# Software-pipelined rank and lookup stage of the two edge sorts (TensorE, VectorE and ScalarE trip order)

A Trainium2 kernel in raw Bass, reviewed for correctness before it was run.

## The reference

~~~python
import numpy as np
import jax
import jax.numpy as jnp
def _softmax(x, axis=-1):
    return jax.nn.softmax(x, axis=axis)
def _gelu(x):
    return jax.nn.gelu(x, approximate=True)
def _silu(x):
    return jax.nn.silu(x)
def _sigmoid(x):
    return jax.nn.sigmoid(x)
def _layernorm(x, axis=-1, eps=1e-05):
    m = jnp.mean(x, axis=axis, keepdims=True)
    v = jnp.var(x, axis=axis, keepdims=True)
    return (x - m) / jnp.sqrt(v + eps)
def _scatter_add(tgt, idx, src, axis=0):
    return tgt.at[idx].add(src)
def _segment_sum(src, seg, n):
    return jax.ops.segment_sum(src, seg, n)
kernel_name = 'mk_gnn_resnorm_d2_gnn_r32_113548'
def setup_inputs(seed: int=0):
    np.random.seed(seed)
    _w = jnp.asarray
    def _rec_inputs():
        import jax
        import jax.numpy as jnp
        _gk = jax.random.key(seed)
        x = -6.415e-05 + 1 * jax.random.normal(jax.random.fold_in(_gk, 1), (10000, 512), jnp.float32)
        src = jax.random.randint(jax.random.fold_in(_gk, 2), (10000,), 0, 10000, jnp.int32)
        dst = jax.random.randint(jax.random.fold_in(_gk, 3), (10000,), 0, 10000, jnp.int32)
        _o = jnp.argsort(dst, stable=True)
        src = src[_o]
        dst = dst[_o]
        return (x, src, dst)
    x, src, dst = _rec_inputs()
    def _L0_gnn_setup():
        import jax, jax.numpy as jnp
        import numpy as np
        N = 625
        E = 250000
        B = 128
        Fin = 512
        Fqk = 512
        Fv = 512
        H = 8
        key = jax.random.key(seed)
        k1, k2, k3, k4 = jax.random.split(key, 4)
        x = jax.random.normal(k1, (N, Fin), dtype=jnp.float32)
        batch = jnp.sort(jax.random.randint(k2, (N,), 0, B)).astype(jnp.int32)
        ei = jax.random.randint(k3, (2, E), 0, N).astype(jnp.int32)
        W = jax.random.normal(k4, (Fin, 2 * Fqk + Fv), dtype=jnp.float32) / np.sqrt(Fin).astype(np.float32)
        return {'x': x, 'batch': batch, 'ei': ei, 'W': W}
    _L0_gnn_all = _L0_gnn_setup()
    _L0_gnn_in = {k: v for k, v in _L0_gnn_all.items() if k in ('W',)}
    del _L0_gnn_all
    def _L1_gnn_setup():
        import jax, jax.numpy as jnp
        import numpy as np
        B = 32
        MAXN = 64
        HEADS = 8
        DH = 64
        M = 256
        D = 512
        EPS = 1e-05
        KEPS = 1e-06
        def _batchnorm(x, g, b):
            mu = jnp.mean(x, axis=0)
            var = jnp.mean((x - mu) ** 2, axis=0)
            return (x - mu) * jax.lax.rsqrt(var + EPS) * g + b
        def _forward(x, batch, edge_index, norm1_g, norm1_b, norm2_g, norm2_b, W_conv, b_conv, Wq, Wk, Wv, Wo, proj):
            N = x.shape[0]
            E = edge_index.shape[1]
            h = x
            xn = _batchnorm(x, norm1_g, norm1_b)
            msg = xn[edge_index[0]]
            agg = jax.ops.segment_sum(msg, edge_index[1], num_segments=N)
            deg = jax.ops.segment_sum(jnp.ones((E,), x.dtype), edge_index[1], num_segments=N)
            agg = agg / jnp.maximum(deg, 1.0)[:, None]
            conv_out = jax.nn.relu(agg @ W_conv + b_conv)
            counts = jax.ops.segment_sum(jnp.ones((N,), jnp.int32), batch, num_segments=B)
            offsets = jnp.concatenate([jnp.zeros((1,), jnp.int32), jnp.cumsum(counts)[:-1]])
            pos = jnp.arange(N, dtype=jnp.int32) - offsets[batch]
            h_dense = jnp.zeros((B, MAXN, D), x.dtype).at[batch, pos].set(h)
            mask = jnp.zeros((B, MAXN), bool).at[batch, pos].set(True)
            def heads(t, W):
                return (t @ W).reshape(B, MAXN, HEADS, DH).transpose(0, 2, 1, 3)
            q, k, v = (heads(h_dense, Wq), heads(h_dense, Wk), heads(h_dense, Wv))
            scale = DH ** (-0.25)
            def phi(t, is_query):
                t = t * scale
                u = jnp.einsum('bhnd,md->bhnm', t, proj)
                diag = 0.5 * jnp.sum(t * t, axis=-1, keepdims=True)
                if is_query:
                    m_ = jnp.max(u, axis=-1, keepdims=True)
                else:
                    m_ = jnp.max(u, axis=(-2, -1), keepdims=True)
                return jnp.exp(u - diag - jax.lax.stop_gradient(m_)) / np.sqrt(M) + KEPS
            qf = phi(q, True)
            kf = phi(k, False) * mask[:, None, :, None]
            vm = v * mask[:, None, :, None]
            kv = jnp.einsum('bhnm,bhnd->bhmd', kf, vm)
            z = 1.0 / (jnp.einsum('bhnm,bhm->bhn', qf, kf.sum(axis=2)) + KEPS)
            attn = jnp.einsum('bhnm,bhmd->bhnd', qf, kv) * z[..., None]
            attn = attn.transpose(0, 2, 1, 3).reshape(B, MAXN, D) @ Wo
            h_attn = attn[batch, pos]
            return _batchnorm(conv_out + h_attn + h, norm2_g, norm2_b)
        key = jax.random.key(seed)
        ks = jax.random.split(key, 10)
        sizes = 1024 + np.arange(B) * 131 % 1025
        N = int(sizes.sum())
        E = N * 8
        batch = jnp.asarray(np.repeat(np.arange(B), sizes), dtype=jnp.int32)
        edge_index = jax.random.randint(ks[0], (2, E), 0, N, dtype=jnp.int32)
        s = 1.0 / np.sqrt(D)
        return {'x': jax.random.normal(ks[1], (N, D), jnp.float32), 'batch': batch, 'edge_index': edge_index, 'norm1_g': jnp.ones((D,), jnp.float32), 'norm1_b': jnp.zeros((D,), jnp.float32), 'norm2_g': jnp.ones((D,), jnp.float32), 'norm2_b': jnp.zeros((D,), jnp.float32), 'W_conv': jax.random.normal(ks[2], (D, D), jnp.float32) * s, 'b_conv': jnp.zeros((D,), jnp.float32), 'Wq': jax.random.normal(ks[3], (D, D), jnp.float32) * s, 'Wk': jax.random.normal(ks[4], (D, D), jnp.float32) * s, 'Wv': jax.random.normal(ks[5], (D, D), jnp.float32) * s, 'Wo': jax.random.normal(ks[6], (D, D), jnp.float32) * s, 'proj': jax.random.normal(ks[7], (M, DH), jnp.float32)}
    _L1_gnn_all = _L1_gnn_setup()
    _L1_gnn_in = {k: v for k, v in _L1_gnn_all.items() if k in ('norm1_g', 'norm1_b', 'norm2_g', 'norm2_b', 'W_conv', 'b_conv', 'Wq', 'Wk', 'Wv', 'Wo', 'proj')}
    del _L1_gnn_all
    return {'x': x, 'src': src, 'dst': dst, 'L0_gnn_W': _L0_gnn_in['W'], 'L1_gnn_norm1_g': _L1_gnn_in['norm1_g'], 'L1_gnn_norm1_b': _L1_gnn_in['norm1_b'], 'L1_gnn_norm2_g': _L1_gnn_in['norm2_g'], 'L1_gnn_norm2_b': _L1_gnn_in['norm2_b'], 'L1_gnn_W_conv': _L1_gnn_in['W_conv'], 'L1_gnn_b_conv': _L1_gnn_in['b_conv'], 'L1_gnn_Wq': _L1_gnn_in['Wq'], 'L1_gnn_Wk': _L1_gnn_in['Wk'], 'L1_gnn_Wv': _L1_gnn_in['Wv'], 'L1_gnn_Wo': _L1_gnn_in['Wo'], 'L1_gnn_proj': _L1_gnn_in['proj']}
def reference(x, src, dst, L0_gnn_W, L1_gnn_norm1_g, L1_gnn_norm1_b, L1_gnn_norm2_g, L1_gnn_norm2_b, L1_gnn_W_conv, L1_gnn_b_conv, L1_gnn_Wq, L1_gnn_Wk, L1_gnn_Wv, L1_gnn_Wo, L1_gnn_proj):
    import jax
    import jax.numpy as jnp
    def _L0_gnn_ref(x, batch, ei, W):
        import jax, jax.numpy as jnp
        import numpy as np
        N = 625
        E = 250000
        B = 128
        Fin = 512
        Fqk = 512
        Fv = 512
        H = 8
        src, dest = (ei[0], ei[1])
        n = x.shape[0]
        Fh = Fqk // H
        Fhv = Fv // H
        scaling = float(Fh) ** (-0.5)
        qkv = x @ W
        q, k, v = jnp.split(qkv, [Fqk, 2 * Fqk], axis=-1)
        q = (q * scaling).reshape(n, H, Fh)
        k = k.reshape(n, H, Fh)
        v = v.reshape(n, H, Fhv)
        qs = q[src]
        ks = k[dest]
        vs = v[dest]
        aw = jnp.einsum('ehf,ehf->eh', qs, ks)
        m = jax.ops.segment_max(aw, src, num_segments=n)
        e = jnp.exp(aw - m[src])
        denom = jax.ops.segment_sum(e, src, num_segments=n)
        alpha = e / denom[src]
        out = jax.ops.segment_sum(alpha[:, :, None] * vs, src, num_segments=n)
        return out.reshape(n, Fv)
    def _L1_gnn_ref(x, batch, edge_index, norm1_g, norm1_b, norm2_g, norm2_b, W_conv, b_conv, Wq, Wk, Wv, Wo, proj):
        import jax, jax.numpy as jnp
        import numpy as np
        B = 32
        MAXN = 64
        HEADS = 8
        DH = 64
        M = 256
        D = 512
        EPS = 1e-05
        KEPS = 1e-06
        def _batchnorm(x, g, b):
            mu = jnp.mean(x, axis=0)
            var = jnp.mean((x - mu) ** 2, axis=0)
            return (x - mu) * jax.lax.rsqrt(var + EPS) * g + b
        def _forward(x, batch, edge_index, norm1_g, norm1_b, norm2_g, norm2_b, W_conv, b_conv, Wq, Wk, Wv, Wo, proj):
            N = x.shape[0]
            E = edge_index.shape[1]
            h = x
            xn = _batchnorm(x, norm1_g, norm1_b)
            msg = xn[edge_index[0]]
            agg = jax.ops.segment_sum(msg, edge_index[1], num_segments=N)
            deg = jax.ops.segment_sum(jnp.ones((E,), x.dtype), edge_index[1], num_segments=N)
            agg = agg / jnp.maximum(deg, 1.0)[:, None]
            conv_out = jax.nn.relu(agg @ W_conv + b_conv)
            counts = jax.ops.segment_sum(jnp.ones((N,), jnp.int32), batch, num_segments=B)
            offsets = jnp.concatenate([jnp.zeros((1,), jnp.int32), jnp.cumsum(counts)[:-1]])
            pos = jnp.arange(N, dtype=jnp.int32) - offsets[batch]
            h_dense = jnp.zeros((B, MAXN, D), x.dtype).at[batch, pos].set(h)
            mask = jnp.zeros((B, MAXN), bool).at[batch, pos].set(True)
            def heads(t, W):
                return (t @ W).reshape(B, MAXN, HEADS, DH).transpose(0, 2, 1, 3)
            q, k, v = (heads(h_dense, Wq), heads(h_dense, Wk), heads(h_dense, Wv))
            scale = DH ** (-0.25)
            def phi(t, is_query):
                t = t * scale
                u = jnp.einsum('bhnd,md->bhnm', t, proj)
                diag = 0.5 * jnp.sum(t * t, axis=-1, keepdims=True)
                if is_query:
                    m_ = jnp.max(u, axis=-1, keepdims=True)
                else:
                    m_ = jnp.max(u, axis=(-2, -1), keepdims=True)
                return jnp.exp(u - diag - jax.lax.stop_gradient(m_)) / np.sqrt(M) + KEPS
            qf = phi(q, True)
            kf = phi(k, False) * mask[:, None, :, None]
            vm = v * mask[:, None, :, None]
            kv = jnp.einsum('bhnm,bhnd->bhmd', kf, vm)
            z = 1.0 / (jnp.einsum('bhnm,bhm->bhn', qf, kf.sum(axis=2)) + KEPS)
            attn = jnp.einsum('bhnm,bhmd->bhnd', qf, kv) * z[..., None]
            attn = attn.transpose(0, 2, 1, 3).reshape(B, MAXN, D) @ Wo
            h_attn = attn[batch, pos]
            return _batchnorm(conv_out + h_attn + h, norm2_g, norm2_b)
        return _forward(x, batch, edge_index, norm1_g, norm1_b, norm2_g, norm2_b, W_conv, b_conv, Wq, Wk, Wv, Wo, proj)
    edge_index = jnp.stack([src, dst])
    batch0 = jnp.zeros((10000,), jnp.int32)
    x = _layernorm(x + _L0_gnn_ref(x, batch0, edge_index, L0_gnn_W), axis=-1)
    x = _layernorm(x + _L1_gnn_ref(x, batch0, edge_index, L1_gnn_norm1_g, L1_gnn_norm1_b, L1_gnn_norm2_g, L1_gnn_norm2_b, L1_gnn_W_conv, L1_gnn_b_conv, L1_gnn_Wq, L1_gnn_Wk, L1_gnn_Wv, L1_gnn_Wo, L1_gnn_proj), axis=-1)
    return x
_drawn_inputs = setup_inputs
def setup_inputs(seed=0):
    import zlib
    import numpy as np
    out = dict(_drawn_inputs(seed))
    spreads = {'L1_gnn_norm1_g': (1.0, 0.2),
     'L1_gnn_norm1_b': (0.0, 0.359),
     'L1_gnn_norm2_g': (1.0, 0.2),
     'L1_gnn_norm2_b': (0.0, 0.1),
     'L1_gnn_b_conv': (0.0, 0.452)}
    factors = {'L1_gnn_Wq': 8.0, 'L1_gnn_Wk': 8.0, 'L1_gnn_Wv': 8.0, 'L1_gnn_Wo': 8.0, 'L1_gnn_proj': 8.0}
    for name, (base, spread) in spreads.items():
        noise = np.random.default_rng([zlib.crc32(name.encode()), seed]).standard_normal(out[name].shape)
        drawn = base * np.exp(spread * noise) if base else spread * noise
        out[name] = jnp.asarray(drawn.astype(out[name].dtype))
    for name, factor in factors.items():
        out[name] = (out[name] * factor).astype(out[name].dtype)
    return out
~~~

## The kernel before

This version passed the check below.

Parts that the change does not touch are left out, as marked.

~~~python
from contextlib import ExitStack
import concourse.bass as bass
from concourse import mybir
F32 = mybir.dt.float32
F32R = mybir.dt.float32r
BF16 = mybir.dt.bfloat16
I32 = mybir.dt.int32
U32 = mybir.dt.uint32
ALU = mybir.AluOpType
ACT = mybir.ActivationFunctionType
AX = mybir.AxisListType
N = 10000
E = 10000
D = 512
H = 8
DH = D // H
KC = D // 128
ROWS = 125
T = N // ROWS
SLOTS = ROWS + 1
NEVER = 16384
BIG = 1e30
ROUND = 12582912.0
LN_EPS = 1e-5
BN_EPS = 1e-5
KEPS = 1e-6
MAXN = 64
M = 256
ds = bass.ds
class Semaphores:
# ... lines 31 to 33 left out
    def take(self, name):
        s = self.own.enter_context(self.nc.semaphore(name))
        self.numbers.append(s.num)
        return s
    def clear(self):
        numbers = sorted(self.numbers)
        with self.nc.Block() as block:
            @block.gpsimd
            def _(pool):
# ... lines 43 to 49 left out
def lasting_constants(nc, ctx):
    c = Buffers()
    c.ident = ctx.enter_context(nc.sbuf_tensor("ident", [128, 128], F32))
    c.ones = ctx.enter_context(nc.sbuf_tensor("ones", [128, 128], F32))
    c.ln_eps = ctx.enter_context(nc.sbuf_tensor("ln_eps", [128, 1], F32))
    c.pool_dma = lambda name: ctx.enter_context(nc.semaphore(name))
    return c
def make_constants(nc, ctx, c):
    def sb(name, shape, dt=F32):
        return ctx.enter_context(nc.sbuf_tensor(name, shape, dt))
# ... lines 60 to 77 left out
    ramps = semaphores.take("ramps_made")
    with nc.Block() as block:
        @block.gpsimd
        def _(pool):
            g = nc.gpsimd
            g.iota(c.ramp_i[:, :], [[1, 128]], base=0, channel_multiplier=0).then_inc(ramps, 1)
            g.iota(c.row_i[:, :], [[0, 1]], base=0, channel_multiplier=1).then_inc(ramps, 1)
            g.iota(c.node_i[:, :], [[ROWS, T]], base=0, channel_multiplier=1).then_inc(ramps, 1)
            pool.wait_ge(cleared, 7)
            for mat, size, base in ((c.ident, 128, 0), (c.shift, SLOTS, -1)):
                g.affine_select(out=mat[0:size, 0:size], in_=mat[0:size, 0:size], compare_op=ALU.not_equal,
                                fill=1.0, base=-base, pattern=[[-1, size]], channel_multiplier=1).then_inc(made, 1)
            g.affine_select(out=c.keep[:, :], in_=c.keep[:, :], compare_op=ALU.not_equal, fill=1.0,
                            base=0, pattern=[[-1, SLOTS]], channel_multiplier=1).then_inc(made, 1)
            g.affine_select(out=c.before[:, :], in_=c.ones[:, :], compare_op=ALU.is_gt, fill=0.0,
                            base=0, pattern=[[-1, 128]], channel_multiplier=1).then_inc(made, 1)
            g.affine_select(out=c.upper[:, :], in_=c.ones[:, :], compare_op=ALU.is_gt, fill=0.0,
                            base=0, pattern=[[1, 128]], channel_multiplier=-1).then_inc(made, 1)
            g.affine_select(out=c.wrap[:, :], in_=c.wrap[:, :], compare_op=ALU.not_equal, fill=1.0,
                            base=-(ROWS * 128 + 1), pattern=[[1, SLOTS]], channel_multiplier=128).then_inc(made, 1)
            g.affine_select(out=c.lift[:, :], in_=c.lift[:, :], compare_op=ALU.not_equal, fill=1.0,
                            base=-128, pattern=[[1, SLOTS]], channel_multiplier=128).then_inc(made, 1)
        @block.vector
        def _(dve):
            v = nc.vector
            for mat in (c.ident, c.shift, c.keep, c.wrap, c.lift, c.zeros):
                v.memset(mat[:, :], 0.0).then_inc(cleared, 1)
            v.memset(c.ones[:, :], 1.0).then_inc(cleared, 1)
            v.memset(c.ln_eps[:, :], LN_EPS)
            dve.wait_ge(ramps, 3)
            v.tensor_copy(c.ramp[:, :], c.ramp_i[:, :])
            v.tensor_copy(c.row[:, :], c.row_i[:, :])
            v.tensor_copy(c.node[:, :], c.node_i[:, :])
            dve.wait_ge(made, 7)
            v.memset(c.keep[0:1, 0:1], 0.0)
            v.memset(c.shift[0:1, 0:2], 0.0)
            v.tensor_copy(c.ident_16[:, :], c.ident[:, :])
            v.tensor_scalar(c.tile_step[:, :], c.ident[:, :], float(ROWS), None, ALU.mult)
            v.tensor_scalar(c.minus_row[:, :], c.row_i[:, :], -1.0, None, ALU.mult)
def pairs(eng, body):
    assert (T // 2 - 1) % 3 == 0
    body(0)
    with eng.Fori(0, (T // 2 - 1) // 3) as i:
        for k in range(3):
            body(3 * i + (1 + k))
def divide(v, dve, link, out, x, rows):
    link(v.tensor_scalar(out[0:rows, :], x[0:rows, :], -62.0, 1.0 / ROWS, ALU.add, ALU.mult))
    link(v.tensor_scalar(out[0:rows, :], out[0:rows, :], ROUND, None, ALU.add))
    link(v.tensor_scalar(out[0:rows, :], out[0:rows, :], -ROUND, None, ALU.add))
def edge_tables(nc, ctx, tag, brief):
    o = Buffers()
    def keep(name, shape, dt=F32):
        return ctx.enter_context(nc.sbuf_tensor(f"{tag}_{name}", shape, dt))
    def only_full(*a):
        return None if brief else keep(*a)
    o.key_row = only_full("key_row", [SLOTS, T], U32)
    o.val_row = keep("val_row", [SLOTS, T], U32)
    o.first_row = only_full("first_row", [SLOTS, T], U32)
    o.first = only_full("first", [SLOTS, T])
    o.key_in = keep("key_in", [SLOTS, T])
    o.key_out = keep("key_out", [SLOTS, T])
    o.cut = only_full("cut", [SLOTS, T])
    o.empty = only_full("empty", [ROWS, T])
    o.empty_row = only_full("empty_row", [SLOTS, T], U32)
    o.has = keep("has", [ROWS, T])
    o.inverse = keep("inverse", [SLOTS, T])
    o.sum_row = keep("sum_row", [SLOTS, T], U32)
    return o
def sort_buffers(nc, own, semaphores, tag, o, key_d, val_d):
    j = Buffers()
    j.o, j.key_d, j.val_d = o, key_d, val_d
    def sb(name, shape, dt=F32):
        return own.enter_context(nc.sbuf_tensor(f"{tag}_{name}", shape, dt))
    def pb(name, rows):
        return [own.enter_context(nc.psum_tensor(f"{tag}_{name}{u}", [rows, 512], F32)) for u in range(2)]
    def sem(name):
        return semaphores.take(f"{tag}_{name}")
    def two(make, name, *a):
        return [make(f"{name}{u}", *a) for u in range(2)]
    j.key_i = sb("key_i", [ROWS, T], I32)
    j.val_i = sb("val_i", [ROWS, T], I32)
    j.digits = sb("digits", [ROWS, T, 2])
    j.key, j.key_tile, j.key_slot, j.key1, j.val1, j.rank, j.start, j.pos, j.pos_tile, j.pos_slot, j.node_cnt, \
        j.empty = (sb(m, [ROWS, T]) for m in (
            "key", "key_tile", "key_slot", "key1", "val1", "rank", "start", "pos", "pos_tile", "pos_slot",
            "node_cnt", "no_edge"))
# ... lines 164 to 180 left out
    j.loaded, j.chain, j.digits_ready, j.base_asked, j.base_ready, j.starts_ready, j.pos_ready, j.sorted_ready, \
        j.sorted_kept, j.edges_ready = (sem(m) for m in (
            "loaded", "chain", "digits_ready", "base_asked", "base_ready", "starts_ready", "pos_ready",
            "sorted_ready", "sorted_kept", "edges_ready"))
    j.hot_ready, j.hist_ready, j.hist_kept, j.column_ready, j.rows_ready, j.far_ready, j.hot_t_ready, j.ranked, \
        j.look_ready, j.looked, j.placed, j.payload_ready, j.payload_used = (two(sem, m) for m in (
            "hot_ready", "hist_ready", "hist_kept", "column_ready", "rows_ready", "far_ready", "hot_t_ready",
            "ranked", "look_ready", "looked", "placed", "payload_ready", "payload_used"))
    return j
def sort_edges(nc, c, jobs):
    with ExitStack() as own:
# ... lines 192 to 194 left out
        with nc.Block() as block:
# ... lines 196 to 201 left out
            def _(dve):
# ... lines 203 to 208 left out
                    return link
                for j in jobs:
                    j.links, j.link = 0, linked(j)
                for j in jobs:
                    link = j.link
                    dve.wait_ge(j.loaded, 32)
                    v.tensor_copy(j.key[:, :], j.key_i[:, :])
                    link(v.tensor_copy(j.val1[:, :], j.val_i[:, :]))
                    v.tensor_scalar(j.key1[:, :], j.key[:, :], 1.0, None, ALU.add)
                    link(v.tensor_scalar(j.val1[:, :], j.val1[:, :], 1.0, None, ALU.add))
                    divide(v, dve, link, j.key_tile, j.key, ROWS)
                    link(v.scalar_tensor_tensor(j.key_slot[:, :], j.key_tile[:, :], -float(ROWS), j.key[:, :],
                                                ALU.mult, ALU.add))
                    v.tensor_copy(j.digits[:, :, 0], j.key_tile[:, :])
                    v.tensor_copy(j.digits[:, :, 1], j.key_slot[:, :]).then_inc(j.digits_ready, 1)
                for j in jobs:
                    dve.wait_ge(j.digits_ready, 1)
                def one_hot(i):
                    for j, u in lanes:
                        dve.wait_ge(j.hist_ready[u], i)
                        v.tensor_scalar(j.slot_hot[u][:, :], c.ramp[0:ROWS, 0:ROWS],
                                        j.key_slot[:, ds(2 * i + u, 1)], None, ALU.is_equal)
                        v.tensor_scalar(j.tile_hot[u][:, :], c.ramp[0:ROWS, 0:T],
                                        j.key_tile[:, ds(2 * i + u, 1)], None,
                                        ALU.is_equal).then_inc(j.hot_ready[u], 1)
                pairs(dve, one_hot)
                for j in jobs:
                    for u in range(2):
                        dve.wait_ge(j.hist_kept[u], T // 2)
                    counts, summed = (m[:, :, :].rearrange("p a t -> p (a t)") for m in (j.counts, j.summed))
                    j.link(v.tensor_tensor_scan(summed, counts, counts, 0.0, ALU.add, ALU.bypass))
                    v.memset(j.ks[:, :], 0.0).then_inc(j.base_asked, 1)
                for j in jobs:
                    link = j.link
                    counts, summed = (m[:, :, :].rearrange("p a t -> p (a t)") for m in (j.counts, j.summed))
                    dve.wait_ge(j.base_ready, 1)
                    link(v.tensor_copy(j.base[:, :], j.edge_p[0:ROWS, 0:1]))
                    link(v.tensor_scalar(j.node_cnt[:, :], j.summed[:, :, T - 1], j.base[:, :], None, ALU.add))
                    v.scalar_tensor_tensor(counts, summed, j.base[:, :], counts,
                                           ALU.add, ALU.subtract).then_inc(j.starts_ready, 1)
                def place_edges(i):
                    for j, u in lanes:
                        dve.wait_ge(j.far_ready[u], i + 1)
                        dve.wait_ge(j.ranked[u], i)
                        v.scalar_tensor_tensor(j.junk[u][:, :], j.rows_p[u][0:ROWS, 0:ROWS],
                                               j.key[:, ds(2 * i + u, 1)],
                                               c.before[0:ROWS, 0:ROWS], ALU.is_equal, ALU.mult,
                                               accum_out=j.rank[:, ds(2 * i + u, 1)]).then_inc(j.ranked[u], 1)
                    for j, u in lanes:
                        dve.wait_ge(j.looked[u], i)
                        dve.wait_ge(j.look_ready[u], i + 1)
                        v.scalar_tensor_tensor(j.junk2[u][:, :], c.ramp[0:ROWS, 0:T],
                                               j.key_tile[:, ds(2 * i + u, 1)], j.look[u][0:ROWS, 0:T],
                                               ALU.is_equal, ALU.mult,
                                               accum_out=j.start[:, ds(2 * i + u, 1)]).then_inc(j.looked[u], 1)
                pairs(dve, place_edges)
                for j in jobs:
                    link = j.link
                    for u in range(2):
                        dve.wait_ge(j.looked[u], T // 2)
                        dve.wait_ge(j.ranked[u], T // 2)
                    link(v.tensor_tensor(j.pos[:, :], j.start[:, :], j.rank[:, :], ALU.add))
                    divide(v, dve, link, j.pos_tile, j.pos, ROWS)
                    link(v.scalar_tensor_tensor(j.pos_slot[:, :], j.pos_tile[:, :], -float(ROWS), j.pos[:, :],
                                                ALU.mult, ALU.add))
                    v.tensor_scalar(j.pos_slot[:, :], j.pos_slot[:, :], 1.0, None, ALU.add).then_inc(j.pos_ready, 1)
                for j in jobs:
                    dve.wait_ge(j.pos_ready, 1)
                def permute(i):
                    for j, u in lanes:
                        dve.wait_ge(j.payload_used[u], i)
                        v.tensor_scalar(j.out_hot[u][:, :], c.ramp[0:ROWS, 0:SLOTS], j.pos_slot[:, ds(2 * i + u, 1)],
                                        None, ALU.is_equal)
                        dve.wait_ge(j.payload_ready[u], i)
                        v.tensor_scalar(j.place_hot[u][:, :], c.ramp[0:ROWS, 0:T], j.pos_tile[:, ds(2 * i + u, 1)],
                                        None, ALU.is_equal).then_inc(j.placed[u], 1)
                pairs(dve, permute)
                for j in jobs:
                    link, o = j.link, j.o
                    dve.wait_ge(j.starts_ready, 1)
                    link(v.tensor_tensor(j.node_cnt[:, :], j.node_cnt[:, :], j.counts[:, :, 0], ALU.subtract))
                    link(v.tensor_scalar(o.has[:, :], j.node_cnt[:, :], 1.0, None, ALU.min))
                    link(v.tensor_scalar(j.empty[:, :], o.has[:, :], -1.0, 1.0, ALU.mult, ALU.add))
                    link(v.tensor_scalar(j.tmp[0:ROWS, :], j.node_cnt[:, :], 1.0, None, ALU.max))
                    link(v.memset(o.inverse[:, :], 0.0))
                    link(v.reciprocal(j.tmp[0:ROWS, :], j.tmp[0:ROWS, :]))
                    link(v.tensor_tensor(o.inverse[0:ROWS, :], j.tmp[0:ROWS, :], o.has[:, :], ALU.mult))
                    link(v.memset(j.tmp_i[:, :], NEVER))
                    if o.empty_row is not None:
                        v.tensor_copy(o.empty[:, :], j.empty[:, :])
                        link(v.scalar_tensor_tensor(j.tmp_i[0:ROWS, :], o.has[:, :], float(NEVER), c.node[:, :],
                                                    ALU.mult, ALU.add))
                        link(v.tensor_copy(o.empty_row[:, :], j.tmp_i[:, :]))
                    link(v.tensor_copy(j.start[:, :], j.counts[:, :, 0]))
                    divide(v, dve, link, j.rank, j.start, ROWS)
                    link(v.scalar_tensor_tensor(j.start[:, :], j.start[:, :], 1.0, j.rank[:, :], ALU.add, ALU.add))
# ... lines 305 to 313 left out
                for j in jobs:
                    link, o = j.link, j.o
                    link(v.tensor_copy(j.vs[:, :], j.sorted_p[:, T:2 * T]))
                    link(v.tensor_scalar(j.tmp[:, :], j.vs[:, :], -1.0, 0.0, ALU.add, ALU.max))
                    link(v.tensor_copy(j.tmp_i[:, :], j.tmp[:, :]))
                    link(v.tensor_copy(o.val_row[:, :], j.tmp_i[:, :]))
                    dve.wait_ge(j.sorted_kept, 1)
                    link(v.tensor_scalar(j.tmp[:, :], j.ks[:, 1:T + 1], -1.0, 0.0, ALU.add, ALU.max))
                    link(v.tensor_copy(j.tmp_i[:, :], j.tmp[:, :]))
                    if o.key_row is not None:
                        link(v.tensor_copy(o.key_row[:, :], j.tmp_i[:, :]))
                    dve.wait_ge(j.edges_ready, 1)
                    v.tensor_copy(o.key_in[:, :], j.edge_p[:, T:2 * T])
                    v.tensor_copy(o.key_out[:, :], j.edge_p[:, 2 * T:3 * T])
                    if o.first is not None:
                        link(v.tensor_tensor(j.same[:, :], j.ks[:, 1:T + 1], j.edge_p[:, 0:T], ALU.is_equal))
                        v.tensor_scalar(o.first[:, :], j.same[:, :], -1.0, 1.0, ALU.mult, ALU.add)
                        v.tensor_scalar(o.cut[:, :], j.same[:, :], -1.0, BIG, ALU.add, ALU.mult)
                        link(v.scalar_tensor_tensor(j.tmp_i[:, :], j.same[:, :], float(NEVER), j.tmp[:, :],
                                                    ALU.mult, ALU.add))
                        v.tensor_copy(o.first_row[:, :], j.tmp_i[:, :])
            @block.gpsimd
            def _(pool):
                for j in jobs:
                    pool.wait_ge(j.digits_ready, 1)
                def take_column(i):
                    for j, u in lanes:
                        pool.wait_ge(j.rows_ready[u], i)
                        nc.gpsimd.tensor_copy(j.column[u][:, :], j.digits[:, ds(2 * i + u, 1), :]
                                              .rearrange("p a b -> p (a b)")).then_inc(j.column_ready[u], 1)
                pairs(pool, take_column)
            @block.scalar
            def _(act):
                for j in jobs:
                    act.wait_ge(j.digits_ready, 1)
                def keep_counts(i):
                    for j, u in lanes:
                        act.wait_ge(j.hist_ready[u], i + 1)
                        nc.scalar.activation(j.counts[:, :, ds(2 * i + u, 1)].rearrange("p a b -> p (a b)"),
                                             j.hist[u][0:ROWS, 0:T], ACT.Copy).then_inc(j.hist_kept[u], 1)
                pairs(act, keep_counts)
                def one_hot_columns(i):
                    for j, u in lanes:
                        act.wait_ge(j.rows_ready[u], i + 1)
                        nc.scalar.activation(j.distance[u][:, :], j.rows_p[u][0:ROWS, ROWS:2 * ROWS], ACT.Square,
                                             bias=c.minus_row[0:ROWS, :]).then_inc(j.far_ready[u], 1)
                    for j, u in lanes:
                        act.wait_ge(j.far_ready[u], i + 1)
                        act.wait_ge(j.look_ready[u], i)
                        nc.scalar.activation(j.slot_hot_t[u][:, :], j.distance[u][:, :], ACT.Relu, scale=-1.0,
                                             bias=c.ones[0:ROWS, 0:1]).then_inc(j.hot_t_ready[u], 1)
                pairs(act, one_hot_columns)
                def fill_places(i):
                    for j, u in lanes:
                        act.wait_ge(j.payload_used[u], i)
                        act.wait_ge(j.placed[u], i + 1)
                        for at, val in ((0, j.key1), (1, j.val1)):
                            last = nc.scalar.activation(j.payload[u][:, at, :], j.place_hot[u][:, :], ACT.Copy,
                                                        scale=val[:, ds(2 * i + u, 1)])
                        last.then_inc(j.payload_ready[u], 1)
                pairs(act, fill_places)
            @block.tensor
            def _(pe):
                t_ = nc.tensor
                def count(i):
                    for j, u in lanes:
                        pe.wait_ge(j.hist_kept[u], i)
                        pe.wait_ge(j.hot_ready[u], i + 1)
                        t_.matmul(j.hist[u][0:ROWS, 0:T], j.slot_hot[u][:, :], j.tile_hot[u][:, :],
                                  start=True, stop=True).then_inc(j.hist_ready[u], 1)
                pairs(pe, count)
                for j in jobs:
                    pe.wait_ge(j.base_asked, 1)
                    t_.matmul(j.edge_p[0:ROWS, 0:1], c.upper[0:ROWS, 0:ROWS],
                              j.summed[:, T - 1, T - 1:T], start=True, stop=True).then_inc(j.base_ready, 1)
                for j in jobs:
                    pe.wait_ge(j.starts_ready, 1)
                def look_up(i):
                    for j, u in lanes:
                        pe.wait_ge(j.column_ready[u], i + 1)
                        pe.wait_ge(j.ranked[u], i)
                        tile, slot = (j.column[u][:, k:k + 1].to_broadcast([ROWS, ROWS]) for k in range(2))
                        t_.matmul(j.rows_p[u][0:ROWS, 0:ROWS], tile, c.tile_step[0:ROWS, 0:ROWS],
                                  start=True, stop=False)
                        t_.matmul(j.rows_p[u][0:ROWS, 0:ROWS], slot, c.ident_16[0:ROWS, 0:ROWS],
                                  start=False, stop=True)
                        t_.matmul(j.rows_p[u][0:ROWS, ROWS:2 * ROWS], slot, c.ident_16[0:ROWS, 0:ROWS],
                                  start=True, stop=True).then_inc(j.rows_ready[u], 1)
                    for j, u in lanes:
                        pe.wait_ge(j.looked[u], i)
                        pe.wait_ge(j.hot_t_ready[u], i + 1)
                        t_.matmul(j.look[u][0:ROWS, 0:T], j.slot_hot_t[u][:, :],
                                  j.counts[:, :, ds(2 * i + u, 1)].rearrange("p a b -> p (a b)"),
                                  start=True, stop=True).then_inc(j.look_ready[u], 1)
                pairs(pe, look_up)
                for j in jobs:
                    for u in range(2):
                        pe.wait_ge(j.looked[u], T // 2)
                    t_.matmul(j.sorted_p[:, 0:2 * T], c.zeros[:, 0:SLOTS], c.zeros[:, 0:2 * T], start=True, stop=False)
                def gather_permuted(i):
                    for j, u in lanes:
                        pe.wait_ge(j.payload_ready[u], i + 1)
                        t_.matmul(j.sorted_p[:, 0:2 * T], j.out_hot[u][:, :],
                                  j.payload[u][:, :, :].rearrange("p a b -> p (a b)"),
                                  start=False, stop=False).then_inc(j.payload_used[u], 1)
                pairs(pe, gather_permuted)
                for j in jobs:
                    t_.matmul(j.sorted_p[:, 0:2 * T], c.zeros[:, 0:SLOTS], c.zeros[:, 0:2 * T],
                              start=False, stop=True).then_inc(j.sorted_ready, 1)
                for j in jobs:
                    ks = j.ks
                    pe.wait_ge(j.sorted_kept, 1)
                    for at, mats in ((0, ((c.shift, 1), (c.wrap, 0))), (T, ((c.keep, 1), (c.lift, 2))),
                                     (2 * T, ((c.keep, 1), (c.lift, 1)))):
                        for k, (mat, first) in enumerate(mats):
                            last = t_.matmul(j.edge_p[:, at:at + T], mat[:, :], ks[:, first:first + T],
                                             start=(k == 0), stop=(k == 1))
                    last.then_inc(j.edges_ready, 1)
def settle(eng):
    eng.nop(nofuse=True)
class Tile:
    def __init__(self, period, i, c, ring=None):
        self.period, self.i, self.c, self.ring = period, i, c, ring or period
        self.par = c % self.ring
        self.turn = i * (period // self.ring) + c // self.ring
        self.buf = c % period
        self.lap = i + c // period
        self.num = period * i + c
    def before(self, n=1):
        return Tile(self.period, self.i, self.c - n, self.ring)
    def after(self):
        return Tile(self.period, self.i, self.c + 1, self.ring)
    def again(self):
        return not isinstance(self.i, int) or self.num >= self.period
    def is_last(self):
        return isinstance(self.i, int) and self.num == T - 1
    def is_zero(self):
        return isinstance(self.i, int) and self.num == 0
def sweep(eng, body, period, ahead, behind, ring=None):
    lo = 1 - (-behind // period)
    hi = (T - ahead) // period
# ... lines 455 to 458 left out
    for s in range(-ahead, lo * period):
        fixed(s)
    with eng.Fori(lo, hi) as i:
        for c in range(period):
            body(lambda k, c=c: Tile(period, i, c + k, ring))
    for s in range(hi * period, T + behind):
        fixed(s)
ROWS_CUT = ((0, 112), (112, ROWS))
TABLES = "natural_log_exp_and_others"
class SplitWeights:
    def __init__(self, nc, ctx, semaphores, name, w_d, lo_col, hi_col):
        n = hi_col - lo_col
        self.nc, self.from_d = nc, w_d.rearrange("(k p) n -> p k n", p=128)[:, :, lo_col:hi_col]
        self.hi = ctx.enter_context(nc.sbuf_tensor(f"{name}_hi", [128, KC, n], F32R))
        self.lo = ctx.enter_context(nc.sbuf_tensor(f"{name}_lo", [128, KC, n], F32R))
        self.raw = ctx.enter_context(nc.sbuf_tensor(f"{name}_raw", [128, KC, n], F32))
# ... lines 475 to 493 left out
def edge_scores(nc, ctx, c, s, x_d, w_d, x1_d, own_d, other_d, acc):
    o = Buffers()
    o.aw = ctx.enter_context(nc.sbuf_tensor("aw_all", [H, E], F32))
    o.cut = ctx.enter_context(nc.sbuf_tensor("cut_all", [H, E + 1], BF16))
    o.run_max = ctx.enter_context(nc.sbuf_tensor("run_max", [H, E + 1], F32))
    with ExitStack() as own:
        semaphores = Semaphores(nc, own)
        def sb(name, shape, dt=F32):
            return own.enter_context(nc.sbuf_tensor(f"a_{name}", shape, dt))
        def pb(name, shape):
            return own.enter_context(nc.psum_tensor(f"a_{name}", shape, F32))
# ... lines 505 to 510 left out
        P = 4
# ... lines 512 to 545 left out
        AHEAD, BEHIND = 3, 2
        with nc.Block() as block:
            @block.sync
            def _(sp):
# ... lines 550 to 798 left out
def attend_edges(nc, ctx, c, s, e, w_d, x1_d, own_d, other_d, acc):
    with ExitStack() as own:
        semaphores = Semaphores(nc, own)
        def sb(name, shape, dt=F32):
            return own.enter_context(nc.sbuf_tensor(f"b_{name}", shape, dt))
        def pb(name, shape):
            return own.enter_context(nc.psum_tensor(f"b_{name}", shape, F32))
# ... lines 806 to 810 left out
        P = 4
# ... lines 812 to 829 left out
        KEYS, PROB = slice(0, SLOTS), slice(128, 128 + H)
# ... lines 831 to 845 left out
        AHEAD, BEHIND = 3, 4
        def place(x):
            return (T - 1) - x.num
        with nc.Block() as block:
            @block.gpsimd
            def _(pool):
# ... lines 852 to 999 left out
            def _(dve):
# ... lines 1001 to 1083 left out
                def centre(x):
                    p = x.par
                    dve.wait_ge(rstd_ready[p], x.turn + 1)
                    settle(dve)
                    v.tensor_scalar(rstd[p][:, :], rstd[p][:, :], s.first[:, ds(place(x), 1)], None, ALU.mult) \
                        .then_inc(masked[p], 1)
                    dve.wait_ge(masked[p], x.turn + 1)
# ... lines 1091 to 1118 left out
def gather_sums(nc, ctx, c, s, x1_d, sums_d, w):
    P = 4
    with ExitStack() as own:
        semaphores = Semaphores(nc, own)
        def sb(name, shape, dt=F32):
            return own.enter_context(nc.sbuf_tensor(f"g_{name}", shape, dt))
# ... lines 1125 to 1133 left out
        sum_p = [own.enter_context(nc.psum_tensor(f"g_sum_p{u}", [SLOTS, 512], F32)) for u in range(P)]
        keys_p = [own.enter_context(nc.psum_tensor(f"g_keys_p{u}", [SLOTS, 512], F32)) for u in range(P)]
# ... lines 1136 to 1140 left out
        AHEAD, BEHIND = 4, 1
        def place(x):
            return (T - 1) - x.num
        with nc.Block() as block:
            @block.gpsimd
            def _(pool):
# ... lines 1147 to 1234 left out
def second_layer_buffers(nc, ctx):
    o, n = Buffers(), Buffers()
    o.first_mix = ctx.enter_context(nc.sbuf_tensor("first_mix", [128, D], F32))
    o.rest_mix = ctx.enter_context(nc.sbuf_tensor("rest_mix", [128, D], F32))
    def keep(name, shape, dt=F32):
        return ctx.enter_context(nc.sbuf_tensor(f"n_{name}", shape, dt))
# ... lines 1241 to 1245 left out
def second_layer_weights(nc, ctx, semaphores, wq_d, wk_d, wv_d, wo_d, proj_d, g_d, b_d, w_d, bias_d):
    w = Buffers()
    def sb(name, shape):
        return ctx.enter_context(nc.sbuf_tensor(f"w_{name}", shape, F32))
# ... lines 1250 to 1266 left out
class FirstNorm:
    def __init__(self, nc, own, semaphores, c, acc, w, o, sums_p, row_p, wide_p):
        self.nc, self.c, self.acc, self.w, self.o = nc, c, acc, w, o
        self.sums_p, self.row_p, self.wide_p = sums_p, row_p, wide_p
        def sb(name, shape):
            return own.enter_context(nc.sbuf_tensor(f"n_{name}", shape, F32))
# ... lines 1273 to 1334 left out
def few_node_attention(nc, c, x1_d, w, o, n, acc):
    MC = M // 128
    W1 = DH + 1
    with ExitStack() as own:
        semaphores = Semaphores(nc, own)
        def sb(name, shape, dt=F32):
            return own.enter_context(nc.sbuf_tensor(f"t_{name}", shape, dt))
# ... lines 1342 to 1358 left out
        bank = [own.enter_context(nc.psum_tensor(f"t_bank{i}", [128, 512], F32)) for i in range(8)]
# ... lines 1360 to 1363 left out
        S = {m: sem(m) for m in names}
        norm = FirstNorm(nc, own, semaphores, c, acc, w, n, bank[7], bank[7], bank[3])
        with nc.Block() as block:
            @block.sync
            def _(sp):
# ... lines 1369 to 1540 left out
def convolve(nc, ctx, c, s, n, mix, x1_d, sums_d, y, acc):
    with ExitStack() as own:
        semaphores = Semaphores(nc, own)
        def sb(name, shape, dt=F32):
            return own.enter_context(nc.sbuf_tensor(f"v_{name}", shape, dt))
# ... lines 1546 to 1549 left out
        def pb(name, shape):
            return own.enter_context(nc.psum_tensor(f"v_{name}", shape, F32))
# ... lines 1552 to 1563 left out
        AHEAD, BEHIND = 2, 2
        with nc.Block() as block:
            @block.gpsimd
            def _(pool):
# ... lines 1568 to 1688 left out
def second_norm(nc, ctx, c, acc, g_d, b_d):
    o = Buffers()
    o.gain = ctx.enter_context(nc.sbuf_tensor("gain", [128, D], F32))
    o.offset = ctx.enter_context(nc.sbuf_tensor("offset", [128, D], F32))
    with ExitStack() as own:
        semaphores = Semaphores(nc, own)
        def sb(name, shape, dt=F32):
            return own.enter_context(nc.sbuf_tensor(f"m_{name}", shape, dt))
# ... lines 1697 to 1701 left out
        sums_p, gain_p, offset_p = (own.enter_context(nc.psum_tensor(f"m_{m}", [128, 512], F32))
                                    for m in ("sums_p", "gain_p", "offset_p"))
        loaded, sums_ready, chain, var_ready, log_ready, rstd_ready, diag_ready, wide_ready = (
            sem(m) for m in ("loaded", "sums_ready", "chain", "var_ready", "log_ready", "rstd_ready", "diag_ready",
                             "wide_ready"))
        with nc.Block() as block:
            @block.sync
            def _(sp):
# ... lines 1710 to 1754 left out
def finish_nodes(nc, ctx, c, b, x1_d, y, out_d):
    P = 4
    with ExitStack() as own:
        semaphores = Semaphores(nc, own)
        def sb(name, shape, dt=F32):
            return own.enter_context(nc.sbuf_tensor(f"f_{name}", shape, dt))
# ... lines 1761 to 1765 left out
        z_p = [own.enter_context(nc.psum_tensor(f"f_z_p{u}", [ROWS, 512], F32)) for u in range(P)]
# ... lines 1767 to 1772 left out
        AHEAD, BEHIND = 4, 4
        with nc.Block() as block:
            @block.sync
            def _(sp):
# ... lines 1777 to 1868 left out
def resnorm_gnn_pair(nc, x, src, dst, w0, g1, b1, g2, b2, w_conv, b_conv, wq, wk, wv, wo, proj, out):
    x1_d = nc.dram_tensor("x1_rows", (N, D), F32, kind="Internal").ap()
    sums_d = nc.dram_tensor("group_sums", (T * SLOTS, D), F32, kind="Internal").ap()
    own_d = nc.dram_tensor("source_rows", (T * SLOTS, D), F32, kind="Internal").ap()
    other_d = nc.dram_tensor("destination_halves", (2, T * 128, KC * SLOTS), F32, kind="Internal").ap()
    with ExitStack() as ctx:
        c = lasting_constants(nc, ctx)
        acc = [ctx.enter_context(nc.sbuf_tensor(f"column_sums{j}", [SLOTS, D], F32)) for j in range(2)]
        by_dst = edge_tables(nc, ctx, "d", True)
        with ExitStack() as first:
            by_src = edge_tables(nc, first, "s", False)
            with ExitStack() as sorting:
                make_constants(nc, sorting, c)
                sort_edges(nc, c, (("s", by_src, src, dst), ("d", by_dst, dst, src)))
            e = edge_scores(nc, first, c, by_src, x, w0, x1_d, own_d, other_d, acc)
            attend_edges(nc, first, c, by_src, e, w0, x1_d, own_d, other_d, acc)
        mix, n = second_layer_buffers(nc, ctx)
        with ExitStack() as weights:
            semaphores = Semaphores(nc, weights)
            w = second_layer_weights(nc, weights, semaphores, wq, wk, wv, wo, proj, g1, b1, w_conv, b_conv)
            gather_sums(nc, ctx, c, by_dst, x1_d, sums_d, w)
            few_node_attention(nc, c, x1_d, w, mix, n, acc)
        y = ctx.enter_context(nc.sbuf_tensor("y", [ROWS, T * D], F32))
# ... lines 1892 to 1894 left out
_INS = ['x', 'src', 'dst', 'L0_gnn_W', 'L1_gnn_norm1_g', 'L1_gnn_norm1_b', 'L1_gnn_norm2_g', 'L1_gnn_norm2_b',
        'L1_gnn_W_conv', 'L1_gnn_b_conv', 'L1_gnn_Wq', 'L1_gnn_Wk', 'L1_gnn_Wv', 'L1_gnn_Wo', 'L1_gnn_proj']
def kernel(**inputs):
    import numpy as _np
    import concourse.bacc as _bacc
    from concourse import mybir as _mybir
    from concourse.bass_utils import run_bass_kernel_spmd as _run
    nc = _bacc.Bacc("TRN2", target_bir_lowering=False, num_devices=1)
    arrays, args = {}, []
    for name in _INS:
        a = _np.ascontiguousarray(inputs[name])
        arrays[f"in_{name}"] = a
        args.append(nc.dram_tensor(f"in_{name}", a.shape, _mybir.dt.from_np(a.dtype), kind="ExternalInput").ap())
    out = nc.dram_tensor("out", (N, D), _mybir.dt.float32, kind="ExternalOutput").ap()
# ... lines 1909 to 1912 left out
~~~

## The change

The placement stage of the edge sort runs two chains per pair of tiles: spreading keys and ranking edges inside a tile, and looking up each edge's start from the counts. The change splits the TensorE and VectorE bodies into these two halves and issues them through `staggered_pairs`, so trip i+1 of the first half is queued before trip i of the second. TensorE can then start the next tile's keys while ScalarE is still producing the one-hot columns for the current lookup. ScalarE keeps its own order and takes one more wait, on `hot_t_ready`, before it refills `distance`.

~~~diff
--- before.py
+++ after.py
@@ -119,8 +119,17 @@
     body(0)
     with eng.Fori(0, (T // 2 - 1) // 3) as i:
         for k in range(3):
             body(3 * i + (1 + k))
+def staggered_pairs(eng, first, second):
+    first(0)
+    first(1)
+    second(0)
+    with eng.Fori(0, (T // 2 - 2) // 2) as i:
+        for k in range(2):
+            first(2 * i + (2 + k))
+            second(2 * i + (1 + k))
+    second(T // 2 - 1)
 def divide(v, dve, link, out, x, rows):
     link(v.tensor_scalar(out[0:rows, :], x[0:rows, :], -62.0, 1.0 / ROWS, ALU.add, ALU.mult))
     link(v.tensor_scalar(out[0:rows, :], out[0:rows, :], ROUND, None, ALU.add))
     link(v.tensor_scalar(out[0:rows, :], out[0:rows, :], -ROUND, None, ALU.add))
@@ -245,24 +254,25 @@
                     link(v.tensor_copy(j.base[:, :], j.edge_p[0:ROWS, 0:1]))
                     link(v.tensor_scalar(j.node_cnt[:, :], j.summed[:, :, T - 1], j.base[:, :], None, ALU.add))
                     v.scalar_tensor_tensor(counts, summed, j.base[:, :], counts,
                                            ALU.add, ALU.subtract).then_inc(j.starts_ready, 1)
-                def place_edges(i):
+                def rank_edges(i):
                     for j, u in lanes:
                         dve.wait_ge(j.far_ready[u], i + 1)
                         dve.wait_ge(j.ranked[u], i)
                         v.scalar_tensor_tensor(j.junk[u][:, :], j.rows_p[u][0:ROWS, 0:ROWS],
                                                j.key[:, ds(2 * i + u, 1)],
                                                c.before[0:ROWS, 0:ROWS], ALU.is_equal, ALU.mult,
                                                accum_out=j.rank[:, ds(2 * i + u, 1)]).then_inc(j.ranked[u], 1)
+                def start_edges(i):
                     for j, u in lanes:
                         dve.wait_ge(j.looked[u], i)
                         dve.wait_ge(j.look_ready[u], i + 1)
                         v.scalar_tensor_tensor(j.junk2[u][:, :], c.ramp[0:ROWS, 0:T],
                                                j.key_tile[:, ds(2 * i + u, 1)], j.look[u][0:ROWS, 0:T],
                                                ALU.is_equal, ALU.mult,
                                                accum_out=j.start[:, ds(2 * i + u, 1)]).then_inc(j.looked[u], 1)
-                pairs(dve, place_edges)
+                staggered_pairs(dve, rank_edges, start_edges)
                 for j in jobs:
                     link = j.link
                     for u in range(2):
                         dve.wait_ge(j.looked[u], T // 2)
@@ -353,8 +363,9 @@
                                              j.hist[u][0:ROWS, 0:T], ACT.Copy).then_inc(j.hist_kept[u], 1)
                 pairs(act, keep_counts)
                 def one_hot_columns(i):
                     for j, u in lanes:
+                        act.wait_ge(j.hot_t_ready[u], i)
                         act.wait_ge(j.rows_ready[u], i + 1)
                         nc.scalar.activation(j.distance[u][:, :], j.rows_p[u][0:ROWS, ROWS:2 * ROWS], ACT.Square,
                                              bias=c.minus_row[0:ROWS, :]).then_inc(j.far_ready[u], 1)
                     for j, u in lanes:
@@ -387,9 +398,9 @@
                     t_.matmul(j.edge_p[0:ROWS, 0:1], c.upper[0:ROWS, 0:ROWS],
                               j.summed[:, T - 1, T - 1:T], start=True, stop=True).then_inc(j.base_ready, 1)
                 for j in jobs:
                     pe.wait_ge(j.starts_ready, 1)
-                def look_up(i):
+                def spread_keys(i):
                     for j, u in lanes:
                         pe.wait_ge(j.column_ready[u], i + 1)
                         pe.wait_ge(j.ranked[u], i)
                         tile, slot = (j.column[u][:, k:k + 1].to_broadcast([ROWS, ROWS]) for k in range(2))
@@ -398,15 +409,16 @@
                         t_.matmul(j.rows_p[u][0:ROWS, 0:ROWS], slot, c.ident_16[0:ROWS, 0:ROWS],
                                   start=False, stop=True)
                         t_.matmul(j.rows_p[u][0:ROWS, ROWS:2 * ROWS], slot, c.ident_16[0:ROWS, 0:ROWS],
                                   start=True, stop=True).then_inc(j.rows_ready[u], 1)
+                def look_up(i):
                     for j, u in lanes:
                         pe.wait_ge(j.looked[u], i)
                         pe.wait_ge(j.hot_t_ready[u], i + 1)
                         t_.matmul(j.look[u][0:ROWS, 0:T], j.slot_hot_t[u][:, :],
                                   j.counts[:, :, ds(2 * i + u, 1)].rearrange("p a b -> p (a b)"),
                                   start=True, stop=True).then_inc(j.look_ready[u], 1)
-                pairs(pe, look_up)
+                staggered_pairs(pe, spread_keys, look_up)
                 for j in jobs:
                     for u in range(2):
                         pe.wait_ge(j.looked[u], T // 2)
                     t_.matmul(j.sorted_p[:, 0:2 * T], c.zeros[:, 0:SLOTS], c.zeros[:, 0:2 * T], start=True, stop=False)
~~~

## The check

The check is the build for the chip, then a run in the instruction-level simulator with its race detector on. The run must end, and the outputs must be finite and agree with the reference within bounds. The ways it can end:

A. it passes
B. a data race: two accesses to the same memory (SBUF, PSUM or DRAM) that nothing orders, a PSUM bank conflict among them
C. a semaphore race: a wait that different increments can meet, or an increment or clear that is not ordered with a wait and can change what the wait sees
D. deadlock or hang: instructions wait on each other for ever, whether the build finds the cycle, the simulator stops, or the run times out
E. NaN or inf turns up in an output or on the way
F. wrong values: finite, but they differ from the reference by more than the check allows
G. a read of memory that was never written or still holds another tile's data, or an access out of bounds
H. the build refuses the kernel: no space, an operand or instruction that the hardware rules do not allow, or a check of the builder such as low-precision accumulation
I. the chip stops the program with an error

## The review, before the run

**Trip counts.** T = 80, so T // 2 = 40. `staggered_pairs` runs first(0), first(1), second(0), then 19 iterations of two steps. These issue first(2..39) and second(1..38), and second(39) closes. Each half runs 0..39 once, in order, so `ranked`, `looked`, `rows_ready` and `look_ready` still end at 40. The tail waits on `T // 2` stay right. Column indices `ds(2 * i + u, 1)` reach 79.

**Deadlock.** The new engine orders are:
- TensorE: spread(i), look_up(i-1), spread(i+1).
- VectorE: rank(i), start(i-1), rank(i+1).
- ScalarE: Square(i), Relu(i), Square(i+1), unchanged.

The waits resolve as follows:
- spread(i) needs `column_ready` i+1, which follows spread(i-1). It also needs `ranked` i, which follows Square(i-1).
- Square(i) needs `hot_t_ready` i, from Relu(i-1). Relu(i-1) needs `look_ready` i-1, from look_up(i-2), which TensorE issues before spread(i).
- look_up(i-1) needs `looked` i-1, from start(i-2), which VectorE issues before rank(i). It also needs `hot_t_ready` i, from Relu(i-1).
- start(i-1) needs `look_ready` i, from look_up(i-1). Nothing before look_up(i-1) waits for start(i-1).

Every arrow points back in the schedule. At the start, spread(1) needs only rank(0) and the second column copy, and look_up(0) needs only Relu(0). There is no cycle.

**Buffers used again.**
- `distance`: this is the place that loses an ordering. Before, Square(i) followed Relu(i-1) because TensorE issued look_up(i-1), which waits on `hot_t_ready`, ahead of spread(i). That path is gone. The added `act.wait_ge(j.hot_t_ready[u], i)` restores it exactly: value i means Relu(i-1) for that lane has read `distance`. The Square-to-Relu read is still held by `far_ready` i+1.
- `slot_hot_t`: Relu(i) waits `look_ready` i, so look_up(i-1) has read it. look_up(i) waits `hot_t_ready` i+1.
- `rows_p`: spread(i) waits `ranked` i. rank(i-1) itself waited `far_ready` i, so both readers are finished.
- `column`: the GpSimd copy waits `rows_ready` i, raised by the last of the three matmuls that read it.
- `look`: look_up(i) waits `looked` i, and start(i) waits `look_ready` i+1.
- `junk`, `junk2`: each is guarded by its own count, `ranked` or `looked`. The old code did not order start(i)'s write against rank(i)'s by semaphore, so the new interleaving asks nothing more of these two names.

**PSUM banks.** Five kinds of PSUM buffer for two jobs cannot all have their own banks, so the omitted allocation must reuse some. The Trainium skill's "PSUM — Partial Sum Buffer" page says two engines on one bank and quadrant collide. The new concurrency is Square(i+1) reading `rows_p` beside look_up(i) writing `look`. The old version already let spread(i+1) write `rows_p` while start(i) read `look`, since of VectorE's counts spread waited only on `ranked`. It also let rank(i) run beside look_up(i). It passed, so the two must be in different banks.

`hist` is finished before `starts_ready`, and so is the base use of `edge_p`. `sorted_p` starts after `looked` 40. rank(39) still precedes the final starts in VectorE order, as before.

**Semaphores.** Each affected semaphore has one incrementing engine and one increment per trip and lane. `hot_t_ready` gains a second waiter, which is harmless because its count only rises. The semaphore set and its clearing do not change.

**Build and numerics.** Index expressions are affine in the loop register as before, and shapes and operands are identical. No arithmetic is reordered: each rank and start column is one independent instruction.

**Least trusted place:** `distance`, together with the omitted allocation lines. The first is closed by the new wait, and the second by concurrency that the old version already had.

Chances: A 93%, B 3%, C 1%, D 1%, E 0.3%, F 0.7%, G 0.3%, H 0.5%, I 0.2%.

Forecast: A

## The result

The version passed the check.

## An earlier try

An earlier version of this change failed with a data race:

~~~text
RaceCondition: Single-core race (core 0)
WRITE(s_distance0) without proper synchronization with prior op READ(s_distance0) which is Activation instruction #165, but this WRITE is only synchronized with Activation instructions through #164.
Prior Instruction I-1034 : ACT Activation wait:S[s_look_ready0]>=0 out=[dt.float32@s_slot_hot_t0_set:[[125, 125], [1, 125]]] in=[dt.float32@s_distance0_set:[[125, 125], [1, 125]], dt.float32@ones_set:[[128, 125], [1, 1]], -1, 0] func=ActivationFunctionType.Relu  update:S[s_hot_t_ready0]++1
Current Instruction I-1054 : ACT Activation wait:S[s_rows_ready0]>=R[Activation_tmp_1051] out=[dt.float32@s_distance0_set:[[125, 125], [1, 125]]] in=[dt.float32@s_rows_p0_set+125:[[512, 125], [1, 125]], dt.float32@minus_row_set:[[1, 125], [1, 1]], 1, 0] func=ActivationFunctionType.Square  update:S[s_far_ready0]++1
~~~

From that version to this one:

~~~diff
--- before.py
+++ after.py
@@ -358,18 +358,19 @@
                     act.wait_ge(j.digits_ready, 1)
                 def keep_counts(i):
                     for j, u in lanes:
                         act.wait_ge(j.hist_ready[u], i + 1)
                         nc.scalar.activation(j.counts[:, :, ds(2 * i + u, 1)].rearrange("p a b -> p (a b)"),
                                              j.hist[u][0:ROWS, 0:T], ACT.Copy).then_inc(j.hist_kept[u], 1)
                 pairs(act, keep_counts)
                 def one_hot_columns(i):
                     for j, u in lanes:
+                        act.wait_ge(j.hot_t_ready[u], i)
                         act.wait_ge(j.rows_ready[u], i + 1)
                         nc.scalar.activation(j.distance[u][:, :], j.rows_p[u][0:ROWS, ROWS:2 * ROWS], ACT.Square,
                                              bias=c.minus_row[0:ROWS, :]).then_inc(j.far_ready[u], 1)
                     for j, u in lanes:
                         act.wait_ge(j.far_ready[u], i + 1)
                         act.wait_ge(j.look_ready[u], i)
                         nc.scalar.activation(j.slot_hot_t[u][:, :], j.distance[u][:, :], ACT.Relu, scale=-1.0,
                                              bias=c.ones[0:ROWS, 0:1]).then_inc(j.hot_t_ready[u], 1)
                 pairs(act, one_hot_columns)
~~~

## Which parts matter

Each of these was run through the same check:

- the change without its part at lines 357 to 357 (from `act.wait_ge(j.rows_ready[u], i + 1)`) of the kernel before: failed with a data race ("RaceCondition: Single-core race (core 0) / WRITE(s_distance0) without proper synchronization with prior op READ(s_distance0) which is Activation instruction #165, but this WRITE is only synchronized with Activation instructions through #164. / Prior Instruction I-1034 : ACT Activation wait:S[s_look_ready0]>=0 out=[dt.float32@s_slot_hot_t0_set:[[125, 125], [1, 125]]] in=[dt.float32@s_distance0_set:[[125, 125], [1, 125]], dt.float32@ones_set:[[128, 125], [1, 1]], -1, 0] func=ActivationFunctionType.Relu  update:S[s_hot_t_ready0]++1")

## Why

**`distance`: decided by the runs.** `Square` writes `j.distance[u]` and `Relu` reads it, both on ScalarE. In the version before, trip i's `Square` could not start before trip i-1's `Relu` had ended, although no ScalarE wait said so. `Relu(i-1)` raised `hot_t_ready`. TensorE waited for it with `pe.wait_ge(j.hot_t_ready[u], i + 1)` in `look_up`, and only then issued the next trip's key matmuls. Those raised `rows_ready`, on which the next `Square` waits.

`staggered_pairs` issues `first(1)` before `second(0)`. The key matmuls of trip i now stand ahead of `look_up(i-1)`, so `rows_ready` at i + 1 no longer implies that `Relu(i-1)` has ended. The added `act.wait_ge(j.hot_t_ready[u], i)` says it directly. Only `Relu` raises that semaphore, once per trip and lane, so the value i means that trip i-1 has read.

The earlier try and the run without that line failed with the same message, as far as the second is printed. The `Relu` I-1034 carries `S[s_look_ready0]>=0`, an immediate zero, so it is trip 0, the peeled call. The `Square` I-1054 waits on a register, so it lies in the loop; its trip is not printed. Being on one engine did not order the pair for the detector.

**The new wait cannot block on later work.** It waits for a ScalarE instruction that stands earlier in ScalarE's own code. `Relu(i-1)` needs `look_ready` i-1 from `look_up(i-2)`, which TensorE issues before `spread_keys(i)`.

**The lead of one trip.** With three leading calls before `second(0)`, TensorE's order is spread(0), spread(1), spread(2), look_up(0). By the printed waits that still drains (not run): spread(2) needs rank(1), which needs `Square(1)`, and that stands before `Relu(1)`.

With four leading calls it would close a cycle (not run). Spread(3) would stand before look_up(0) and wait for rank(2), hence for `Square(2)`. That stands behind `Relu(1)` on ScalarE, which waits for `look_ready` 1 from look_up(0).

**Other buffers.**
- `rows_p`: spread waits `pe.wait_ge(j.ranked[u], i)`. The rank behind that count had waited `dve.wait_ge(j.far_ready[u], i + 1)`, so both readers are finished.
- `slot_hot_t`: `act.wait_ge(j.look_ready[u], i)` holds the refill until the previous lookup has read it.
- `look`: `pe.wait_ge(j.looked[u], i)` holds the next lookup until VectorE has read the last.
- `column`: `pool.wait_ge(j.rows_ready[u], i)` follows the last of the three matmuls that read it.

Dropping any of these waits was not run.

**Counts.** T is 80, so each half has 40 trips. The loop turns 19 times; its last step issues first(39) and second(38), and second(39) closes. 38 divides by 2, so nothing is skipped. Unlike `pairs`, the new helper has no assert; another T could leave 39 or another trip out (not run).

**PSUM.** The allocation lines are left out. The old order already allowed TensorE to write `rows_p` while VectorE read `look`, and rank(i) to read `rows_p` beside look_up(i). It passed, which points to separate banks.

**Not settled.** The runs remove one line only. They do not show which other waits are needed, nor whether the staggering saves time.

## On a chip

No run on a chip is shown. The simulator demanded a semaphore between a ScalarE read and a later ScalarE write of the same buffer; the Trainium skill's "VectorE: DVE Perf Modes" page reports stale same-engine read-after-write on VectorE, but nothing shown measures this write-after-read on ScalarE. What a chip would return without the wait, and what the staggering gains there, therefore stay open.

## The review in hindsight

The forecast was right, and the step that decided it was the one on `distance`: "Before, Square(i) followed Relu(i-1) because TensorE issued look_up(i-1), which waits on `hot_t_ready`, ahead of spread(i). That path is gone." It found an ordering that no line of the old ScalarE code stated, saw that the reorder removed it, and read the exact value the new wait needs: "value i means Relu(i-1) for that lane has read `distance`." The earlier try and the run with that line removed fail on just this pair.

The deadlock walk also holds: it followed the waits it listed back through the three engine orders and found no arrow to later work. It did not list rank(i)'s wait on `far_ready`, which leads to Square(i) and so adds no such arrow. The bank question was answered from concurrency the old version already allowed, which is the best the printed code permits. No real flaw appears; it could have noted that `staggered_pairs`, unlike `pairs`, asserts nothing about T.

## What to carry to other kernels

When one engine's instruction order is changed, list every ordering that other engines got through it for free, including pairs of instructions on a single other engine. Here a write after a read on ScalarE had been ordered by semaphores only by way of TensorE's program order, and moving TensorE's work one trip ahead made it a race until ScalarE waited on its own semaphore. Check that the added wait's value names the exact earlier reader and that this reader cannot depend on the instruction being held back.
